# A change to a kernel

A Trainium2 kernel in raw Bass. Each change is traced through the code before it is run; then its result is given, and at the end why.

## The inputs

From the reference program:

~~~python
kernel_name = 'mk_gnn_ffn_d1_gnn_r8_e6a30b'
~~~

The reference program's inputs, by name, type and shape:

~~~text
x: float32 [6250, 256]
src: int32 [200000]
dst: int32 [200000]
L0_gnn_W: float32 [256, 256]
L0_gnn_b: float32 [256]
L0_ffn_W_gat: float32 [256, 16]
L0_ffn_att_src: float32 [4, 4]
L0_ffn_att_dst: float32 [4, 4]
L0_ffn_b_gat: float32 [16]
L0_ffn_ln_gamma: float32 [16]
L0_ffn_ln_beta: float32 [16]
L0_ffn_W1: float32 [4, 256, 512]
L0_ffn_b1: float32 [4, 512]
L0_ffn_W2: float32 [4, 512, 256]
L0_ffn_b2: float32 [4, 256]
L0_ffn_edge_index: int32 [2, 131072]
~~~

## The kernel

This version passes the check below. Parts that the changes do not touch are left out, as marked.

~~~python
import concourse.bass as bass
from concourse import mybir
from concourse.alu_op_type import AluOpType as ALU
from contextlib import ExitStack
F32 = mybir.dt.float32
BF16 = mybir.dt.bfloat16
I32 = mybir.dt.int32
ACT = mybir.ActivationFunctionType
AX = mybir.AxisListType
P = 128
KEY_BIAS = 0x10000000
FIELD = 0x1FFF
LOW_BITS = 7
# ... lines 14 to 56 left out
PLANS = {"first": sort_plan(FIRST_W, True), "second": sort_plan(SECOND_W, True), "route": sort_plan(ROUTE_W, False)}
WIDTHS = {"first": FIRST_W, "second": SECOND_W, "route": ROUTE_W}
TURNS = {net: [s for s in PLANS[net][0] if s[0] == "turn"] for net in PLANS}
def gnn_ffn_kernel(nc, x, src, dst, gnn_W, gnn_b, W_gat, att_src, att_dst, b_gat, ln_gamma, ln_beta,
                   W1, b1, W2, b2, edge_index, out):
    N, D = x.shape
# ... lines 63 to 65 left out
    HEADS = att_src.shape[0]
    FEAT = HEADS * EXP
# ... lines 68 to 73 stand in the diff
    NBP = NB + 1
    TAIL = N - (NB - 1) * P
# ... lines 76 to 81 left out
    assert sum(C_E) == E1
    WIN = 2
    G = WIN * P
    RING = 8
    PRING = 3
# ... lines 87 to 89 left out
    C_WINS = [-(-e // G) for e in C_E]
    C_STEPS = [w + NB - 1 for w in C_WINS]
    WIN_FROM, STEP_FROM = (0, C_WINS[0]), (0, C_STEPS[0])
    WINS, STEPS = sum(C_WINS), sum(C_STEPS)
# ... lines 94 to 105 left out
    CHT = 4
    NCH = NB // CHT
    REST = NB - NCH * CHT
    GW = -(-(E2 + P * MARKS) // (P * GG * NCH))
    HCOLS = E2_W
    TG = GW * GG * NCH
    BLOCK_WAITS = 9
    NS = FEAT + HEADS
    NC = NS + HEADS + 1
    ctx = ExitStack()
    with ctx:
        dram = lambda n, s, d=F32: nc.dram_tensor(n, s, d, kind="Internal").ap()
        brow_d = dram("brow_d", (3, WX), BF16)
# ... lines 119 to 125 stand in the diff
            return ctx.enter_context(nc.sbuf_tensor(name, shape, dt))
        def sem(name):
            return ctx.enter_context(nc.semaphore(name))
# ... lines 129 to 138 stand in the diff
        r_dst = big[:, o + E2_W:o + 2 * E2_W].bitcast(I32)
        o += 2 * E2_W
        key2 = big[:, o - 2 * E2_W:o - 2 * E2_W + TG + 1].bitcast(I32)
        raw_at = o
        edge_rows = big[:, raw_at:raw_at + 2 * FIRST_W + 2 * RAW_W[1]]
        ROWS_AT = (0, 2 * FIRST_W)
        rows_raw, cols_raw = [], []
        for c in range(CHUNKS):
            rows_raw.append(big[:, o:o + RAW_W[c]].bitcast(I32))
            cols_raw.append(big[:, o + (FIRST_W, RAW_W[1])[c]:o + (FIRST_W, RAW_W[1])[c] + RAW_W[c]].bitcast(I32))
            o += 2 * (FIRST_W, RAW_W[1])[c]
        tile_rows = [edge_rows[:, ROWS_AT[c]:ROWS_AT[c] + C_W[c]] for c in range(CHUNKS)]
        tile_cols = [edge_rows[:, ROWS_AT[c] + (FIRST_W, RAW_W[1])[c]:ROWS_AT[c] + (FIRST_W, RAW_W[1])[c] + C_W[c]].bitcast(I32)
                     for c in range(CHUNKS)]
        block_over = big[:, o:o + C_STEPS[1]]
        o += C_STEPS[1]
        dig_hi, dig_lo = big[:, o:o + HCOLS], big[:, o + HCOLS:o + 2 * HCOLS]
# ... lines 156 to 163 stand in the diff
                size *= d
            columns = big[:, area[0]:area[0] + size]
            area[0] += size
# ... lines 167 to 171 left out
        edge_ring = over(GG, GW, ROW)
        head_row = over(ROW)
# ... lines 174 to 187 left out
        nsum = over(NB, ROW)
        nw = [over(NB * FEAT) for _ in range(3)]
        nv = [over(NB) for _ in range(14)]
        score = [over(NB) for _ in range(EXP)]
# ... lines 192 to 198 stand in the diff
        mid = sb("mid", [P, RING * WIN * P])
        onehot = mid[:, :].rearrange("p (r t c) -> p r t c", r=RING, t=WIN)
        junk = sb("junk", [P, RAW_W[1]], BF16)
        yst = mid[:, :].rearrange("p (s n c) -> p s n c", s=2, n=CHT)
        step_iota = sb("step_iota", [P, C_STEPS[1]])
        xn = flat[:, 0:4 * D].rearrange("p (u c) -> p u c", u=2)
        xT = flat[:, 4 * D:8 * D].rearrange("p (u c) -> p u c", u=2)
        hst = flat[:, 8 * D:8 * D + 4 * DX].rearrange("p (u t c) -> p u t c", u=2, t=2)
        wraw = flat[:, 8 * D + 4 * DX:10 * D + 4 * DX].rearrange("p (k c) -> p k c", k=KC)
        wt = flat[:, 10 * D + 4 * DX:10 * D + 4 * DX + KC * WX].rearrange("p (k c) -> p k c", k=KC)
# ... lines 209 to 215 left out
        ones = sb("ones", [P, P])
# ... lines 217 to 226 left out
        wait_tab = late[0:1, 0:STEPS].bitcast(I32)
        ring_tab = late[32:33, 0:STEPS].bitcast(I32)
        node_tab = late[64:65, 0:STEPS].bitcast(I32)
# ... lines 230 to 234 left out
        table = late[:, CHT * KC * P:].rearrange("p (n f) -> p n f", f=ROW)
        small = sb("small", [P, 16])
        small_i = sb("small_i", [P, 5], I32)
        end_idx = sb("end_idx", [P, 64], I32)
        histo = sb("histo", [P, 3, 65])
        last_row = sb("last_row", [P, P])
        edge_idx = sb("edge_idx", [P, TG], I32)
        starts = sb("starts", [P, TG + 1])
        inside = sb("inside", [P, TG + 1])
        stats = sb("stats", [P, NBP, 6])
# ... lines 245 to 257 stand in the diff
        gpar = sb("gpar", [P, 3, FEAT])
        weights = sb("weights", [P, EXP * (KC * HID + FC * D)])
        w1s = weights[:, 0:EXP * KC * HID].rearrange("p (e k f) -> p e k f", e=EXP, k=KC)
        w2s = weights[:, EXP * KC * HID:].rearrange("p (e k f) -> p e k f", e=EXP, k=FC)
        b1s = sb("b1s", [P, EXP, FC])
        b2s = sb("b2s", [1, EXP, D])
# ... lines 264 to 270 left out
        head_i = sb("head_i", [P, 3], I32)
        ps = ctx.enter_context(nc.psum_tensor("ps", [P, 8 * 512], F32))
        bank = lambda b: ps[:, b * 512:(b + 1) * 512]
# ... lines 274 to 278 left out
        S = {}
        def s(name):
            if name not in S:
                S[name] = sem(name)
            return S[name]
# ... lines 284 to 287 left out
        consts = s("consts")
# ... lines 289 to 301 left out
        onehot_ready, step_done, step_added = s("onehot_ready"), s("step_done"), s("step_added")
        digits_in, digit_ready, digit_done = s("digits_in"), s("digit_ready"), s("digit_done")
        keys2_ready, keys2_stored, keys2_in = s("keys2_ready"), s("keys2_stored"), s("keys2_in")
# ... lines 305 to 311 stand in the diff
        xc_in, up_done, act_done, down_done, y_copied = (s("xc_in"), s("up_done"), s("act_done"),
                                                         s("down_done"), s("y_copied"))
# ... lines 314 to 322 left out
        stats_in, fin_step, fin_out = s("stats_in"), s("fin_step"), s("fin_out")
# ... lines 324 to 350 left out
        COST = {"low": 1.37, "high": 1.35, "flip": 0.5, "lay": 1.2, "tiles": 5.0, "keys": 4.0, "save": 0.3, "flags": 9.0}
        def place(entries, first, last):
            total = sum(COST.get(entry[0], 0.7) for _, entry in entries)
            where, at, spent = [], first, 0.0
            for net, entry in entries:
                at = max(at, first + int((last - first - 8) * spent / total))
# ... lines 357 to 375 left out
        for at, net, entry in SIDE:
# ... lines 377 to 390 left out
        def _(sp):
# ... lines 392 to 394 left out
            def load_x(m):
                a, b = X_PARTS[m], min(X_PARTS[m + 1], NB - 1)
                sp.dma_start(nodes3[:, a:b, 0:D], x[a * P:b * P, :].rearrange("(n p) c -> p n c", p=P)).then_inc(x_in[m], 16)
            load_x(0)
            sp.dma_start(wraw[:, :, :], gnn_W.rearrange("(k p) c -> p k c", p=P)).then_inc(w_in, 16)
            sp.dma_start(brow[:, 0, 0:D], gnn_b.rearrange("(a c) -> a c", a=1)).then_inc(w_in, 16)
            sp.dma_start(bcol[:, :], gnn_b.rearrange("(k p) -> p k", p=P), allow_slow_non_contiguous=True).then_inc(w_in, 16)
            sp.dma_start(wg[:, :, 0:FEAT], W_gat.rearrange("(k p) f -> p k f", p=P)).then_inc(wg_in, 16)
            for q, a in enumerate((att_src, att_dst)):
                sp.dma_start(att[:, q, :], a.rearrange("(o h) e -> o (h e)", o=1).to_broadcast([P, FEAT])).then_inc(wg_in, 16)
            load_x(1)
            sp.wait_ge(consts, 1)
            load_x(2)
            sp.dma_start(nodes3[0:TAIL, NB - 1, 0:D], x[(NB - 1) * P:N, :]).then_inc(x_in[2], 16)
# ... lines 409 to 415 left out
            for q, a in enumerate((b_gat, ln_gamma, ln_beta)):
                sp.dma_start(gpar[:, q, :], a.rearrange("(o f) -> o f", o=1).to_broadcast([P, FEAT])).then_inc(w2_in, 16)
# ... lines 418 to 427 left out
            def store_h(u, par):
                sp.wait_ge(h_copied, u + 1)
                sp.dma_start(h_u[:, bass.ds(u, 1), :, :].rearrange("p o t c -> p (o t) c"),
                             hst[:, par, :, :]).then_inc(h_stored[par], 16)
# ... lines 432 to 458 left out
            with sp.Fori(turn_over + 1, WINS // RING) as i:
                for j in range(RING):
                    note_window(i, j)
                    free_window(i * RING + j - RELEASE)
            for j in range(WINS % RING):
# ... lines 464 to 470 stand in the diff
            with sp.Fori(0, UNITS // 2) as i:
                for par in range(2):
                    store_xT(2 * i + par, par)
            store_xT(UNITS - 1, 0)
            for par in range(2):
                sp.wait_ge(xT_stored[par], 16 * (UNITS // 2 + 1 - par))
            def load_chunk(start, tiles):
                sp.dma_start(xc[:, 0:tiles, :], xT_d[:, bass.ds(start, tiles), :]).then_inc(xc_in, 16)
# ... lines 479 to 493 left out
            with sp.Fori(1, NCH) as i:
# ... lines 495 to 498 left out
            def load_final(q, j):
                sp.dma_start(fin_slot[j].rearrange("p t e c -> p t (e c)"),
                             y_d[bass.ds(q * 2 * P, 2 * P), :, :].rearrange("(t p) e c -> p t (e c)", p=P)).then_inc(fin_in[j], 16)
# ... lines 502 to 508 stand in the diff
                for j in range(FR):
                    store_final(i * FR + j)
                    load_final((i + 1) * FR + j, j)
            for j in range(FR):
                store_final(PAIRS - FR + j)
# ... lines 514 to 524 stand in the diff
            nc.gpsimd.affine_select(out=ident[:, :], in_=ident[:, :], compare_op=ALU.not_equal, fill=1.0, base=0,
                                    pattern=[[-1, P]], channel_multiplier=1).then_inc(consts, 1)
            nc.gpsimd.affine_select(out=tri[:, :], in_=tri[:, :], compare_op=ALU.is_ge, fill=0.0, base=0,
                                    pattern=[[1, P]], channel_multiplier=-1).then_inc(consts, 1)
            nc.gpsimd.memset(ones[:, :], 1.0).then_inc(consts, 1)
            nc.gpsimd.memset(zero_bf[:, :], 0.0).then_inc(consts, 1)
            nc.gpsimd.iota(iota_i[:, :], [[0, 1]], base=0, channel_multiplier=1).then_inc(consts, 1)
            nc.gpsimd.iota(iota_c[:, :], [[1, P]], base=0, channel_multiplier=0,
                           allow_small_or_imprecise_dtypes=True).then_inc(consts, 1)
            nc.gpsimd.iota(thr[:, :], [[-P, NBP]], base=0, channel_multiplier=0,
                           allow_small_or_imprecise_dtypes=True).then_inc(consts, 1)
            nc.gpsimd.iota(step_iota[:, :], [[1, C_STEPS[1]]], base=0, channel_multiplier=0,
                           allow_small_or_imprecise_dtypes=True).then_inc(consts, 1)
            nc.gpsimd.iota(mark_iota[:, :], [[1, ROUTE_MARKS]], base=0, channel_multiplier=ROUTE_MARKS).then_inc(consts, 1)
            nc.gpsimd.iota(node_iota[:, :], [[P, 64]], base=0, channel_multiplier=1,
                           allow_small_or_imprecise_dtypes=True).then_inc(consts, 1)
            nc.gpsimd.memset(ones_bf[:, :], 1.0).then_inc(consts, 1)
            def normalise(u):
                par = u % 2
                pool.wait_ge(norm1_ready, sum(2 * u >= a for a in NORM_PARTS[:-1]))
                if u >= 2:
# ... lines 546 to 552 stand in the diff
            nc.gpsimd.tensor_copy(brow_parts[:, 0, :], brow[:, 0, :]).then_inc(bias_ready, 1)
            pool.wait_ge(bias_ready, 1)
            nc.gpsimd.tensor_tensor(brow[:, 1, :], brow[:, 0, :], brow_parts[:, 0, :], ALU.subtract).then_inc(bias_ready, 1)
# ... lines 556 to 558 left out
            nc.gpsimd.tensor_tensor(brow[:, 0, :], brow[:, 1, :], brow_parts[:, 1, :], ALU.subtract).then_inc(bias_ready, 1)
# ... lines 560 to 565 left out
            for c in range(CHUNKS):
                pool.wait_ge(tiles_ready, c + 1)
                for w in range(C_WINS[c]):
# ... lines 569 to 571 left out
                    for t in range(WIN):
                        at = WIN * w + t
                        nc.gpsimd.indirect_dma_start(
                            gathered[:, n % RING, t, :], None, h_d[:, :],
                            bass.IndirectOffsetOnAxis(ap=tile_cols[c][:, at:at + 1], axis=0)).then_inc(rows_in[n % RING], 16)
            pool.wait_ge(table_stored, 16)
            pool.wait_ge(slot_ready, 1)
            nc.gpsimd.indirect_dma_start(
                head_row, None, tab_d[:, :], bass.IndirectOffsetOnAxis(ap=head_i[:, 0:1], axis=0)).then_inc(head_in, 16)
            def gather_block(i, g, first):
# ... lines 582 to 585 left out
                for q in range(GW):
                    nc.gpsimd.indirect_dma_start(
                        edge_ring[:, g, q, :], None, tab_d[:, :],
                        bass.IndirectOffsetOnAxis(ap=gat_slot[:, g, q:q + 1], axis=0)).then_inc(gat_in[g], 16)
# ... lines 590 to 597 left out
            for n in range(NB):
                nc.gpsimd.indirect_dma_start(
                    nsum[:, n, :], None, sums_d[:, :],
                    bass.IndirectOffsetOnAxis(ap=end_idx[:, n:n + 1], axis=0)).then_inc(node_sums_in, 16)
        @block.scalar
        def _(act):
            turns_done = [0]
            def turn_copies(net, cur, way):
# ... lines 606 to 608 left out
                if net == "first":
                    nc.scalar.activation(to[:, 0:256], bank(0)[:, 0:256], ACT.Copy).then_inc(turn_copied, 1)
# ... lines 611 to 615 left out
                if way == "F":
                    nc.scalar.activation(to[:, 1024:1024 + left], bank(7)[:, 0:left], ACT.Copy).then_inc(turn_copied, 1)
                else:
                    nc.scalar.activation(to[0:left, 1024:1152], bank(7)[0:left, 0:P], ACT.Copy).then_inc(turn_copied, 1)
            def count_signs(q):
                c, b = divmod(q, NBP)
                if q == 0 or q == NBP:
                    act.wait_ge(raw_in[c], 32 * (c + 1))
                    act.wait_ge(consts, 16)
# ... lines 625 to 628 left out
            def deviations(m):
                a, b = NORM_PARTS[m], NORM_PARTS[m + 1]
                act.wait_ge(var1_ready, m + 1)
                nc.scalar.activation(std[:, a:b], mv[:, a:b, 1], ACT.Sqrt).then_inc(std1_ready, 1)
            def copy_xT(u):
# ... lines 634 to 636 left out
                nc.scalar.activation(xT[:, u % 2, :], bank(4 + u % 2), ACT.Copy).then_inc(xT_ready, 1)
            def copy_h(u):
                par = u % 2
                act.wait_ge(h_done, u + 1)
                if u >= 2:
                    act.wait_ge(h_stored[par], 8 * (u - par))
                nc.scalar.activation(nodes3[:, 2 * u:2 * u + 2, D:DX], h_banks[par][:, :, DX:WX], ACT.Copy)
                nc.scalar.activation(hst[:, par, :, :], h_banks[par][:, :, 0:DX], ACT.Copy).then_inc(h_copied, 1)
# ... lines 645 to 650 left out
            act.wait_ge(wt_turned, 1)
            nc.scalar.activation(wt[:, :, 0:D], bank(7).rearrange("p (k c) -> p k c", k=KC), ACT.Copy)
# ... lines 653 to 659 stand in the diff
            for turn, (_, cur, way) in enumerate(TURNS["first"]):
                for u in UNIT_AT[turn]:
                    unit(u)
                    if signs_done < NBP:
# ... lines 664 to 668 left out
            assert signs_done == NBP
# ... lines 670 to 683 left out
            def rows_of_step(k):
# ... lines 685 to 693 left out
                nc.scalar.activation(step_rows[:, k % ROWS_RING, :], edge_rows[:, bass.ds(rows_at[k - load_start(k)], WIN)], ACT.Copy).then_inc(rows_ready, 1)
# ... lines 695 to 718 left out
            nc.scalar.activation(std[:, :], mv[:, :, 1], ACT.Sqrt).then_inc(std_ready, 1)
            def copy_xT2(u, par, first):
                act.wait_ge(xn2_turned, u + 1)
                if not first:
                    act.wait_ge(xT_stored[par], 8 * (u - par))
                nc.scalar.activation(xT[:, par, :], bank(4 + par), ACT.Copy).then_inc(xT2_ready, 1)
# ... lines 725 to 730 left out
            def expert_chunk(i, tiles, first, blocks):
                for e in range(EXP):
# ... lines 733 to 741 left out
                    nc.scalar.activation(yst[:, e % 2, 0:tiles, :].rearrange("p n c -> p (n c)"),
                                         ps[:, 1024:1024 + tiles * D], ACT.Copy).then_inc(y_copied, 1)
# ... lines 744 to 758 left out
        def _(pe):
            pe.wait_ge(consts, 4)
            pe.wait_ge(w_in, 48)
            for k in range(KC):
                for m in range(KC):
                    last = nc.tensor.transpose(bank(7)[:, (k * KC + m) * P:(k * KC + m + 1) * P],
                                               wraw[:, m, k * P:(k + 1) * P], ident[:, :])
# ... lines 766 to 780 stand in the diff
                pe.wait_ge(ready, u + 1)
                if not first:
                    pe.wait_ge(until, u - 1)
                for t in range(2 * KC):
                    last = nc.tensor.transpose(bank(4 + par)[:, t * P:(t + 1) * P], xn[:, par, t * P:(t + 1) * P], ident[:, :])
                last.then_inc(turned_x, 1)
            def multiply_h(u, par, first):
# ... lines 788 to 790 left out
                for t in range(2):
                    o = h_banks[par][:, t, 0:WX]
                    for k in range(KC):
                        at = (t * KC + k) * P
# ... lines 795 to 798 left out
            def turn(net, cur, way, lay=None):
# ... lines 800 to 807 left out
                for n, b in enumerate(order):
# ... lines 809 to 811 left out
                    rows = min(P, width - b * P)
# ... lines 813 to 818 left out
            def lay_steps(c, n):
                stage, half = LAYS[c][n]
                tab = ps_tab[c]
# ... lines 822 to 827 left out
                if stage == 0:
                    pe.wait_ge(sums_ready, (c + 1) * NBP)
                    nc.tensor.matmul(tab[0:NB, 0:1], signsum[:, c, 0:NB], ones[:, 0:1], start=True, stop=True)
                    nc.tensor.matmul(tab[0:NB, 1:2], signsum[:, c, 1:NBP], ones[:, 0:1], start=True, stop=True).then_inc(count_done, 1)
                elif stage == 1:
                    nc.tensor.matmul(tab[0:NB, 2:3], tri[0:NB, 0:NB], small[0:NB, 3:4], start=True, stop=True).then_inc(count_done, 1)
                elif stage == 2:
                    nc.tensor.matmul(tab[:, 0:b - a], ones[0:NB, :], over, start=True, stop=True).then_inc(steps_done, 1)
                else:
                    nc.tensor.matmul(tab[:, 0:b - a], split_all[0:NB, :], over, start=True, stop=True).then_inc(steps_done, 1)
# ... lines 838 to 851 left out
            pe.wait_ge(consts, 7)
            nc.tensor.matmul(ps_hist, zero_bf[:, :], zero_bf[:, 0:64], start=True, stop=False)
            pe.wait_ge(tab_ready, 1)
            def step(k):
                if k == STEP_FROM[1]:
                    pe.wait_ge(tab_ready, 2)
                windows = pe.value_load(wait_tab[0:1, k:k + 1], min_val=1, max_val=WINS)
                slot = pe.value_load(ring_tab[0:1, k:k + 1], min_val=0, max_val=(RING - 1) * WIN * DX)
                pe.wait_ge(onehot_ready, k + 1)
                if k >= PRING:
                    pe.wait_ge(step_added, k + 1 - PRING)
# ... lines 863 to 918 left out
            nc.tensor.transpose(bank(5)[:, NS:2 * NS], run_m[:, 0:P], ident[0:NS, 0:NS]).then_inc(runs_turned, 1)
# ... lines 920 to 925 left out
        def _(dve):
            V = nc.vector
            n = [0]
            def done(ins):
                n[0] += 1
                ins.then_inc(vec, 1)
                dve.wait_ge(vec, n[0])
# ... lines 933 to 977 left out
            def turn_end(net, cur, way):
                to = sortbuf[net][1 - cur]
                turns_done[0] += 1
                dve.wait_ge(turned, 2 * turns_done[0])
                if net == "first":
# ... lines 983 to 996 stand in the diff
            dve.wait_ge(raw_in[0], 32)
            dve.wait_ge(consts, 13)
            done(V.tensor_scalar(bits[:, :], iota_i[:, :], 1, None, ALU.bitwise_and))
            done(V.tensor_scalar(sign[:, :], bits[:, :], 2.0, -1.0, ALU.mult, ALU.add))
            V.tensor_scalar_add(thr[:, :], thr[:, :], 0.5).then_inc(consts, 1)
            V.memset(brow[:, 0, DX:WX], 0.0)
            V.memset(rows_raw[1][MORE:P, 1024:RAW_W[1]], 0x3FFF).then_inc(consts, 1)
# ... lines 1004 to 1022 left out
            def chunk_tiles(c):
                net = ("first", "second")[c]
                at = PLANS[net][1]
# ... lines 1026 to 1032 left out
            def lay_steps(c, n):
# ... lines 1034 to 1036 left out
                tab = ps_tab[c]
# ... lines 1038 to 1041 left out
                if stage == 0:
# ... lines 1043 to 1050 left out
                    done(V.tensor_tensor(small[0:NB, 6:7], small[0:NB, 9:10], small[0:NB, 8:9], ALU.subtract))
                    done(V.tensor_tensor(small[0:NB, 3:4], small[0:NB, 6:7], small[0:NB, 5:6], ALU.add))
                    dve.sem_inc(steps_ready, 1)
                    done(V.tensor_scalar(split_all[0:NB, :], ones[0:NB, :], small[0:NB, 5:6], None, ALU.mult))
                elif stage == 1:
                    done(V.tensor_copy(small[0:NB, 4:5], tab[0:NB, 2:3]))
                    done(V.tensor_scalar(block_over[0:NB, 0:C_STEPS[c]], step_iota[0:NB, 0:C_STEPS[c]], small[0:NB, 4:5], None, ALU.is_ge))
# ... lines 1058 to 1064 stand in the diff
                    done(V.scalar_tensor_tensor(out=w, in0=step_iota[:, a:b], scalar=1.0, in1=tab[:, 0:b - a], op0=ALU.mult, op1=ALU.subtract))
                    done(V.tensor_scalar(w, w, float(C_WINS[c] - 1), float(WIN_FROM[c]), ALU.min, ALU.add))
                    V.tensor_scalar_add(wait_tab[:, k], w[0:1, :], 1.0)
                    V.tensor_scalar(row_tab[:, k], w[0:1, :], float(WIN), float(ROWS_AT[c] - WIN * WIN_FROM[c]), ALU.mult, ALU.add)
                    done(V.tensor_copy(ring_tab[:, k], w[32:33, :]))
                    done(V.tensor_scalar(ring_tab[:, k], ring_tab[:, k], RING - 1, None, ALU.bitwise_and))
                    done(V.tensor_scalar(ring_tab[:, k], ring_tab[:, k], float(WIN * DX), None, ALU.mult))
# ... lines 1072 to 1075 left out
                else:
# ... lines 1077 to 1079 left out
                    if b == C_WINS[c]:
                        end = WIN_FROM[c] + b
                        done(V.memset(free_tab[:, end - 1:end], STEP_FROM[c] + C_STEPS[c]))
# ... lines 1083 to 1085 left out
            def attention_weights():
                dve.wait_ge(wg_in, 48)
                for q in range(2):
                    done(V.tensor_tensor(att_w[:, :, :], wg[:, :, 0:FEAT], att[:, q, :].unsqueeze(1).to_broadcast([P, KC, FEAT]), ALU.mult))
                    last = V.tensor_reduce(wg[:, :, FEAT + q * HEADS:FEAT + (q + 1) * HEADS],
                                           att_w[:, :, :].rearrange("p k (h e) -> p k h e", h=HEADS), axis=AX.X, op=ALU.add)
# ... lines 1092 to 1101 stand in the diff
                V.tensor_scalar_add(mv[:, a:b, 1], mv[:, a:b, 1], EPS).then_inc(var1_ready, 1)
            def deviations(m):
                a, b = NORM_PARTS[m], NORM_PARTS[m + 1]
                dve.wait_ge(std1_ready, m + 1)
                V.reciprocal(rstd[:, a:b], std[:, a:b]).then_inc(norm1_ready, 1)
# ... lines 1107 to 1124 left out
            for at, which in enumerate(FIRST_STEPS):
                if at == 16:
                    dve.wait_ge(x_in[0], 16)
                    done(tile_stats(range(STAT_FIRST)))
                    for b in range(STAT_FIRST):
                        last = V.bn_aggr(mv[:, b, :], stats[:, b, :])
                    done(last)
# ... lines 1132 to 1137 stand in the diff
                    turn_begin()
                    first_gap(gap)
# ... lines 1140 to 1145 left out
            V.tensor_scalar(dig_hi[:, 0:E2_W].bitcast(I32), r_dst, 7, None, ALU.logical_shift_right)
            done(V.tensor_scalar(dig_lo[:, 0:E2_W].bitcast(I32), r_dst, P - 1, None, ALU.bitwise_and))
            V.tensor_scalar(dig_hi[:, 0:E2_W], dig_hi[:, 0:E2_W].bitcast(I32), -1.0, None, ALU.mult)
# ... lines 1149 to 1155 stand in the diff
                V.memset(s0[:, E2_W:T_W["route"]], KEY_BIAS | 0x63FFDFFF)
                done(V.scalar_tensor_tensor(out=r_src, in0=r_dst, scalar=14, in1=r_src,
                                            op0=ALU.logical_shift_left, op1=ALU.bitwise_or))
                V.tensor_scalar(s0[:, 0:E2_W], r_src, KEY_BIAS | 0x2000, None, ALU.bitwise_or)
                marks = s0[0:MORE, E2_W:E2_W + ROUTE_MARKS]
                done(V.scalar_tensor_tensor(out=marks, in0=mark_iota[0:MORE, :], scalar=14, in1=mark_iota[0:MORE, :],
                                            op0=ALU.logical_shift_left, op1=ALU.bitwise_or))
                done(V.tensor_scalar(marks, marks, KEY_BIAS, None, ALU.bitwise_or))
                done(V.tensor_scalar(f0, f0, sign[:, 0:1], None, ALU.mult))
            def route_flags():
                dve.wait_ge(keys2_in, 16)
                V.tensor_scalar(head_i[:, 1:2], key2[:, 0:1], 14 + 7, 63, ALU.logical_shift_right, ALU.bitwise_and)
                V.tensor_scalar(head_i[:, 2:3], key2[:, 0:1], 14, P - 1, ALU.logical_shift_right, ALU.bitwise_and)
                V.tensor_scalar(head_i[:, 0:1], key2[:, 0:1], 14, FIELD, ALU.logical_shift_right, ALU.bitwise_and)
# ... lines 1170 to 1176 stand in the diff
            def spread(k):
                dve.wait_ge(rows_ready, k + 1)
                if k >= RING:
                    dve.wait_ge(step_done, k + 1 - RING)
                V.scalar_tensor_tensor(out=onehot[:, k % RING, :, :], in0=ps_iota.unsqueeze(1).to_broadcast([P, WIN, P]),
# ... lines 1182 to 1188 stand in the diff
                    dve.wait_ge(step_added, k)
# ... lines 1190 to 1209 stand in the diff
                    kind = entry[0]
                    if kind == "begin":
# ... lines 1212 to 1224 left out
                        dve.sem_inc(keys2_ready, 1)
                    elif kind == "flags":
# ... lines 1227 to 1244 stand in the diff
            dve.wait_ge(digit_done, HCOLS + 1)
            counts, last_counts, ends_at = histo[:, 0, :], histo[:, 1, :], histo[:, 2, 0:64]
# ... lines 1247 to 1249 left out
            done(V.tensor_copy(last_counts[:, 1:65], ps_tab[1][:, 0:64]))
            def normalise(u, par, first):
# ... lines 1252 to 1258 stand in the diff
            for par in range(2):
                normalise(par, par, True)
            with dve.Fori(1, UNITS // 2) as i:
                for par in range(2):
                    normalise(2 * i + par, par, False)
# ... lines 1264 to 1266 left out
            done(V.tensor_tensor(ends_at, counts[:, 1:65], counts[:, 0:64], ALU.subtract))
# ... lines 1268 to 1285 left out
            def router_block(i, g, more):
# ... lines 1287 to 1292 left out
                rows = edge_ring[:, g, :, :]
                dve.wait_ge(gat_in[g], (i + 1) * (16 * GW))
                if more:
                    V.tensor_copy(gat_slot[:, g, :], edge_idx[:, bass.ds((k + GG) * GW, GW)]).then_inc(slot_ready, 1)
# ... lines 1297 to 1310 left out
                V.tensor_tensor(expo[:, :, HEADS:2 * HEADS], m_run[:, 0:GW, :], m_run[:, 1:GW + 1, :], ALU.subtract).then_inc(block_expo, 1)
# ... lines 1312 to 1324 left out
                V.tensor_copy(carry_sum, rows[:, GW - 1, 0:NS]).then_inc(block_summed, 1)
                assert waits[0] == BLOCK_WAITS
            dve.wait_ge(table_stored, 16)
# ... lines 1328 to 1341 left out
            V.tensor_tensor(run_e[:, 1, :], run_m[:, 0:P], run_m[:, 1:P + 1], ALU.subtract).then_inc(run_expo, 1)
# ... lines 1343 to 1366 left out
            V.tensor_tensor(shares[:, 1, :, :], m_carried, m_node, ALU.subtract).then_inc(share_expo, 1)
# ... lines 1368 to 1412 left out
            V.tensor_tensor(nv[12], nv[12], nv[0], ALU.subtract).then_inc(d_ready, 1)
# ... lines 1414 to 1421 left out
            def combine(q, j, n_in, rows, tiles):
                dve.wait_ge(fin_in[j], 16 * n_in)
                for e in range(EXP):
# ... lines 1425 to 1431 stand in the diff
                for j in range(FR):
                    combine(i * FR + j, j, i + 1, P, 2)
            combine(PAIRS, 0, PAIRS // FR + 1, TAIL, 1)
# ... lines 1435 to 1452 left out
~~~

## The check

Each version is built for the chip and then run in the instruction-level simulator with its race detector on. The run must end, and the outputs must be finite and agree with the reference within bounds. A version can fail by a data race, a semaphore race, a deadlock, NaN or inf, wrong values, a read of memory that it has not written, or a refusal by the build. The simulator fills memory that was never written with NaN and refuses most reads of bytes that still belong to an earlier tile.

## Change 1, to the kernel above

~~~diff
--- before.py
+++ after.py
@@ -68,6 +68,7 @@
     ROW = FEAT + 2 * HEADS
     DX = D + ROW
     WX = DX + ROW
+    NX = DX + 6
     KC = D // P
     FC = HID // P
     NB = -(-N // P)
@@ -119,7 +120,7 @@
         keys2_d = dram("keys2_d", (P * ROUTE_W,), I32)
         h_d = dram("h_d", (NBP * P, DX))
         xT_d = dram("xT_d", (P, NBP, KC * P))
-        tab_d = dram("tab_d", (NBP * P, ROW))
+        tab_d = dram("tab_d", (P * NBP, ROW))
         y_d = dram("y_d", (NB * P, EXP, D))
         sums_d = dram("sums_d", (P * TG, ROW))
         def sb(name, shape, dt=F32):
@@ -129,10 +130,11 @@
         BLOCKS = {net: -(-WIDTHS[net] // P) for net in WIDTHS}
         T_W = {net: BLOCKS[net] * P for net in WIDTHS}
         SORT_AREA = max(2 * T_W["route"] + 2 * E2_W + FIRST_W * 2 + 2 * RAW_W[1] + C_STEPS[1] + 2 * HCOLS + STEPS, 11460)
-        big = sb("big", [P, NBP * DX + SORT_AREA])
-        nodes = big[:, 0:NBP * DX]
-        nodes3 = nodes.rearrange("p (n c) -> p n c", c=DX)
-        o = NBP * DX
+        big = sb("big", [P, NBP * NX + SORT_AREA])
+        nodes = big[:, 0:NBP * NX]
+        nodes3 = nodes.rearrange("p (n c) -> p n c", c=NX)
+        node_stats = nodes3[:, :, DX:NX]
+        o = NBP * NX
         sortbuf = {net: [big[:, o:o + T_W[net]], big[:, o + T_W["route"]:o + T_W["route"] + T_W[net]]] for net in T_W}
         o += 2 * T_W["route"]
         r_src = big[:, o:o + E2_W].bitcast(I32)
@@ -156,8 +158,8 @@
         o += 2 * HCOLS
         block_base = big[:, o:o + STEPS]
         o += STEPS
-        assert o <= NBP * DX + SORT_AREA
-        area = [NBP * DX]
+        assert o <= NBP * NX + SORT_AREA
+        area = [NBP * NX]
         def over(*shape):
             size = 1
             for d in shape:
@@ -192,7 +194,7 @@
         rank = [over(NB) for _ in range(EXP)]
         den = over(NB, HEADS)
         gate = over(EXP, NB)
-        assert area[0] <= NBP * DX + SORT_AREA
+        assert area[0] <= NBP * NX + SORT_AREA
         gathered = sb("gathered", [P, RING, WIN, DX])
         flat = gathered[:, :, :, :].rearrange("p r t c -> p (r t c)")
         hidden = flat[:, 0:2 * FC * CHT * P].rearrange("p (s f c) -> p s f c", s=2, f=FC)
@@ -245,13 +247,11 @@
         mv = sb("mv", [P, NBP, 2])
         std = sb("std", [P, NBP])
         rstd = sb("rstd", [P, NBP])
-        nmr = sb("nmr", [P, NBP])
         brow = mid[0:1, 1216:1216 + 2 * WX].rearrange("p (a c) -> p a c", a=2)
         brow_parts = late[0:1, 0:3 * WX // 2].bitcast(BF16).rearrange("p (a c) -> p a c", a=3)
         bias3 = sb("bias3", [3, WX], BF16)
         ones_bf = sb("ones_bf", [3, P], BF16)
         bcol = sb("bcol", [P, KC])
-        wg_sum = sb("wg_sum", [P, ROW])
         wg = sb("wg", [P, KC, ROW])
         att_w = sb("att_w", [P, KC, FEAT])
         att = sb("att", [P, 2, FEAT])
@@ -305,7 +305,7 @@
         hist_copied, hist_summed = s("hist_copied"), s("hist_summed")
         xn2_ready, xn2_turned, xT2_ready = s("xn2_ready"), s("xn2_turned"), s("xT2_ready")
         xT_stored = [s("xT_stored0"), s("xT_stored1")]
-        wg_ready = s("wg_ready")
+        wg_ready, wg_summed = s("wg_ready"), s("wg_summed")
         table_ready, table_stored, ends_ready = s("table_ready"), s("table_stored"), s("ends_ready")
         slot_ready, gathers_begun = s("slot_ready"), s("gathers_begun")
         gat_in = [s(f"gat_in{g}") for g in range(GG)]
@@ -464,7 +464,7 @@
                 note_window(WINS // RING, j)
                 free_window(WINS - WINS % RING + j - RELEASE)
             sp.wait_ge(table_ready, 1)
-            sp.dma_start(tab_d.rearrange("(n p) f -> p n f", p=P), table[:, :, :]).then_inc(table_stored, 16)
+            sp.dma_start(tab_d.rearrange("(p n) f -> p n f", p=P), table[:, :, :]).then_inc(table_stored, 16)
             def store_xT(u, par):
                 sp.wait_ge(xT2_ready, u + 1)
                 sp.dma_start(xT_d[:, bass.ds(2 * u, 2), :], xT[:, par, :].rearrange("p (t c) -> p t c", t=2)).then_inc(xT_stored[par], 16)
@@ -502,7 +502,7 @@
             def store_final(q):
                 sp.wait_ge(fin_step, 2 * EXP * (q + 1))
                 sp.dma_start(out[bass.ds(q * 2 * P, 2 * P), :].rearrange("(t p) c -> p t c", p=P),
-                             nodes[:, bass.ds(q * 2 * DX, 2 * DX)].rearrange("p (t c) -> p t c", t=2)[:, :, 0:D]).then_inc(fin_out, 16)
+                             nodes[:, bass.ds(q * 2 * NX, 2 * NX)].rearrange("p (t c) -> p t c", t=2)[:, :, 0:D]).then_inc(fin_out, 16)
             for j in range(FR):
                 load_final(j, j)
             with sp.Fori(0, PAIRS // FR - 1) as i:
@@ -514,11 +514,11 @@
                 if j == 0:
                     sp.dma_start(fin_slot[0][0:TAIL, 0, :, :], y_d[(NB - 1) * P:N, :, :]).then_inc(fin_in[0], 16)
             sp.wait_ge(fin_step, (2 * PAIRS + 1) * EXP)
-            sp.dma_start(out[(NB - 1) * P:N, :], nodes[0:TAIL, (NB - 1) * DX:(NB - 1) * DX + D]).then_inc(fin_out, 16)
+            sp.dma_start(out[(NB - 1) * P:N, :], nodes[0:TAIL, (NB - 1) * NX:(NB - 1) * NX + D]).then_inc(fin_out, 16)
             sp.wait_ge(fin_out, 16 * (PAIRS + 1))
         @block.gpsimd
         def _(pool):
-            nc.gpsimd.memset(nodes[:, (NB - 1) * DX:NBP * DX], 0.0).then_inc(consts, 1)
+            nc.gpsimd.memset(nodes[:, (NB - 1) * NX:NBP * NX], 0.0).then_inc(consts, 1)
             nc.gpsimd.memset(ident[:, :], 0.0).then_inc(consts, 1)
             nc.gpsimd.memset(tri[:, :], 1.0).then_inc(consts, 1)
             pool.wait_ge(consts, 3)
@@ -546,7 +546,7 @@
                     pool.wait_ge(xn_turned, u - 1)
                 for t in range(2):
                     b = 2 * u + t
-                    last = nc.gpsimd.tensor_scalar(xn[:, par, t * D:(t + 1) * D], nodes[:, b * DX:b * DX + D],
+                    last = nc.gpsimd.tensor_scalar(xn[:, par, t * D:(t + 1) * D], nodes[:, b * NX:b * NX + D],
                                                    mv[:, b, 0:1], rstd[:, b:b + 1], ALU.subtract, ALU.mult)
                 last.then_inc(xn_ready, 1)
             pool.wait_ge(wt_copied, 1)
@@ -653,7 +653,6 @@
             act.wait_ge(wt_turned, 2)
             nc.scalar.activation(wt[:, :, D:DX], bank(6)[:, 0:KC * ROW].rearrange("p (k c) -> p k c", k=KC), ACT.Copy)
             nc.scalar.activation(brow[0:1, 0, D:DX], bank(6)[0:1, KC * ROW:(KC + 1) * ROW], ACT.Copy)
-            nc.scalar.activation(wg_sum[:, :], bank(6)[:, (KC + 1) * ROW:(KC + 2) * ROW], ACT.Copy)
             nc.scalar.activation(wt[:, :, DX:WX], wg[:, :, :], ACT.Copy).then_inc(wt_copied, 1)
             deviations(0)
             signs_done = EARLY_SIGNS
@@ -766,15 +765,16 @@
             last.then_inc(wt_turned, 1)
             pe.wait_ge(consts, 6)
             pe.wait_ge(wg_ready, 1)
+            for m in range(KC):
+                last = nc.tensor.matmul(bank(6)[:, 0:ROW], ones[:, :], wg[:, m, :], start=(m == 0), stop=(m == KC - 1))
+            last.then_inc(wg_summed, 1)
+            pe.wait_ge(wg_ready, 2)
             for k in range(KC):
                 for m in range(KC):
                     nc.tensor.matmul(bank(6)[:, k * ROW:(k + 1) * ROW], wraw[:, m, k * P:(k + 1) * P], wg[:, m, :],
                                      start=(m == 0), stop=(m == KC - 1))
             for m in range(KC):
-                nc.tensor.matmul(bank(6)[0:1, KC * ROW:(KC + 1) * ROW], bcol[:, m:m + 1], wg[:, m, :], start=(m == 0), stop=(m == KC - 1))
-            for m in range(KC):
-                last = nc.tensor.matmul(bank(6)[:, (KC + 1) * ROW:(KC + 2) * ROW], ones[:, :], wg[:, m, :],
-                                        start=(m == 0), stop=(m == KC - 1))
+                last = nc.tensor.matmul(bank(6)[0:1, KC * ROW:(KC + 1) * ROW], bcol[:, m:m + 1], wg[:, m, :], start=(m == 0), stop=(m == KC - 1))
             last.then_inc(wt_turned, 1)
             pe.wait_ge(wt_copied, 1)
             def turn_x(u, par, ready, turned_x, first, until):
@@ -983,14 +983,9 @@
                     done(V.tensor_copy(to[:, 256:512], bank(1)[:, 0:256]))
                 dve.wait_ge(turn_copied, turns_done[0])
             def layer_stats():
-                PER = 10
-                with dve.Fori(0, NBP // PER) as i:
-                    for b in range(PER):
-                        V.bn_stats(stats[:, bass.ds(i * PER + b, 1), :].rearrange("p o s -> p (o s)"),
-                                   nodes[:, bass.ds((i * PER + b) * DX, D)]).then_inc(stats_in, 1)
-                dve.wait_ge(stats_in, NBP)
+                dve.wait_ge(stats_in, C_STEPS[1] + 1)
                 for b in range(NBP):
-                    last = V.bn_aggr(mv[:, b, :], stats[:, b, :])
+                    last = V.bn_aggr(mv[:, b, :], node_stats[:, b, :])
                 done(last)
                 done(V.tensor_scalar_add(mv[:, :, 1], mv[:, :, 1], EPS))
                 dve.sem_inc(var_ready, 1)
@@ -1058,7 +1053,7 @@
                     dve.sem_inc(steps_ready, 1)
                 elif stage == 2:
                     V.tensor_scalar(block_base[:, k], tab[:, 0:b - a], float(P), None, ALU.mult)
-                    done(V.tensor_scalar(node_tab[:, k], tab[64:65, 0:b - a], float(DX), None, ALU.mult))
+                    done(V.tensor_scalar(node_tab[:, k], tab[64:65, 0:b - a], float(NX), None, ALU.mult))
                     dve.sem_inc(steps_ready, 1)
                 elif stage == 3:
                     w = window_of[:, 0:b - a]
@@ -1092,10 +1087,14 @@
                     if q == 0:
                         done(last)
                 last.then_inc(wg_ready, 1)
+            def centre_weights():
+                dve.wait_ge(wg_summed, 1)
+                V.scalar_tensor_tensor(out=wg[:, :, :], in0=bank(6)[:, 0:ROW].unsqueeze(1).to_broadcast([P, KC, ROW]), scalar=-1.0 / D,
+                                       in1=wg[:, :, :], op0=ALU.mult, op1=ALU.add).then_inc(wg_ready, 1)
             def tile_stats(tiles):
                 last = None
                 for b in tiles:
-                    last = V.bn_stats(stats[:, b, :], nodes[:, b * DX:b * DX + D])
+                    last = V.bn_stats(stats[:, b, :], nodes[:, b * NX:b * NX + D])
                 return last
             def variances(m):
                 a, b = NORM_PARTS[m], NORM_PARTS[m + 1]
@@ -1132,6 +1131,8 @@
                     variances(0)
                 if at == 20:
                     attention_weights()
+                if at == 23:
+                    centre_weights()
                 if at == 24:
                     deviations(0)
                 if which[0] == "turn":
@@ -1149,7 +1150,6 @@
             V.tensor_scalar(dig_lo[:, 0:E2_W], dig_lo[:, 0:E2_W].bitcast(I32), -1.0, None, ALU.mult)
             V.tensor_scalar(last_row[:, :], ones[:, :], ident[:, P - 1:P], None, ALU.mult)
             V.tensor_scalar_add(digit_axis[:, :], iota_c[:, :], 0.5).then_inc(digits_in, 1)
-            done(V.scalar_tensor_tensor(out=nmr[:, :], in0=mv[:, :, 0], scalar=-1.0, in1=rstd[:, :], op0=ALU.mult, op1=ALU.mult))
             def route_keys():
                 f0 = sortbuf["route"][0]
                 s0 = f0.bitcast(I32)
@@ -1170,7 +1170,11 @@
                 done(V.tensor_scalar(edge_idx[:, :], key2[:, 0:TG], FIELD, None, ALU.bitwise_and))
                 V.tensor_copy(head_node[:, :], head_i[:, 1:3])
                 V.tensor_scalar_min(head_i[:, 0:1], head_i[:, 0:1], N - 1)
-                V.tensor_scalar_min(edge_idx[:, :], edge_idx[:, :], N - 1)
+                done(V.tensor_scalar_min(edge_idx[:, :], edge_idx[:, :], N - 1))
+                for at, low in ((head_i[:, 0:1], head_i[:, 1:2]), (edge_idx[:, :], starts[:, 0:TG].bitcast(I32))):
+                    done(V.tensor_scalar(low, at, P - 1, None, ALU.bitwise_and))
+                    done(V.tensor_scalar(at, at, LOW_BITS, None, ALU.logical_shift_right))
+                    done(V.scalar_tensor_tensor(out=at, in0=low, scalar=float(NBP), in1=at, op0=ALU.mult, op1=ALU.add))
                 done(V.tensor_scalar(key2, key2, 13, 1, ALU.logical_shift_right, ALU.bitwise_and))
                 V.tensor_copy(inside[:, :], key2)
                 done(V.tensor_scalar(starts[:, :], key2, -1.0, 1.0, ALU.mult, ALU.add))
@@ -1182,7 +1186,10 @@
                                        scalar=block_base[:, k:k + 1],
                                        in1=step_rows[:, k % ROWS_RING, :].unsqueeze(2).to_broadcast([P, WIN, P]),
                                        op0=ALU.add, op1=ALU.is_equal).then_inc(onehot_ready, 1)
-            nodes_at = [None]
+            nodes_at, last_col = [None], [None]
+            def block_stats(k):
+                dve.wait_ge(step_added, k + 1)
+                V.bn_stats(nodes[:, bass.ds(last_col[0] + DX, 6)], nodes[:, bass.ds(last_col[0], D)]).then_inc(stats_in, 1)
             def add_step(k):
                 dve.wait_ge(step_done, k + 1)
                 if k:
@@ -1190,20 +1197,19 @@
                 if starts_load(k):
                     n = load_count(k)
                     nodes_at[:] = nc.values_load_multi_w_load_instructions(
-                        node_tab[0:1, k:k + n], engines=(mybir.EngineType.DVE,), min_val=0, max_val=NB * DX,
+                        node_tab[0:1, k:k + n], engines=(mybir.EngineType.DVE,), min_val=0, max_val=NB * NX,
                         skip_runtime_bounds_check_because="a step's block is one of the NBP blocks")[1]
                 col = nodes_at[k - load_start(k)]
+                if k > STEP_FROM[1]:
+                    dve.wait_ge(stats_in, k - STEP_FROM[1] + 1)
                 V.tensor_tensor(nodes[:, bass.ds(col, DX)], nodes[:, bass.ds(col, DX)], ps_step[k % PRING], ALU.add).then_inc(step_added, 1)
+                last_col[0] = col
             def over_features(a):
                 return a.unsqueeze(2).to_broadcast([P, NBP, ROW])
-            def over_nodes(a):
-                return a.unsqueeze(1).to_broadcast([P, NBP, ROW])
             own = nodes3[:, :, D:DX]
-            shift = mid[:, 0:NBP * ROW].rearrange("p (n f) -> p n f", f=ROW)
             dve.wait_ge(h_copied, UNITS)
             done(V.tensor_copy(ps_iota, iota_c[:, :]))
-            done(V.tensor_tensor(shift, over_features(nmr[:, :]), over_nodes(wg_sum[:, :]), ALU.mult))
-            done(V.tensor_tensor(own, own, shift, ALU.subtract))
+            V.bn_stats(node_stats[:, NB, :], nodes3[:, NB, 0:D]).then_inc(stats_in, 1)
             done(V.tensor_tensor(own, own, over_features(std[:, :]), ALU.mult))
             for k in range(STEPS):
                 for net, entry in DVE_AT[k]:
@@ -1227,18 +1233,19 @@
                         route_flags()
                     else:
                         sort_step(net, entry)
+                if k - PRING > STEP_FROM[1]:
+                    block_stats(k - PRING - 1)
                 spread(k)
                 if k >= PRING:
                     add_step(k - PRING)
             for k in range(STEPS - PRING, STEPS):
+                block_stats(k - 1)
                 add_step(k)
-            dve.wait_ge(step_added, STEPS)
+            block_stats(STEPS - 1)
             layer_stats()
-            done(V.tensor_tensor(table[:, :, :], over_features(mv[:, :, 0]), over_nodes(wg_sum[:, :]), ALU.mult))
-            done(V.tensor_tensor(table[:, :, :], own, table[:, :, :], ALU.subtract))
             dve.wait_ge(std_ready, 1)
             done(V.reciprocal(rstd[:, :], std[:, :]))
-            V.tensor_tensor(table[:, :, :], table[:, :, :], over_features(rstd[:, :]), ALU.mult).then_inc(table_ready, 1)
+            V.tensor_tensor(table[:, :, :], own, over_features(rstd[:, :]), ALU.mult).then_inc(table_ready, 1)
             dve.sem_inc(slot_ready, 1)
             for g in range(GG):
                 V.tensor_copy(gat_slot[:, g, :], edge_idx[:, g * GW:(g + 1) * GW]).then_inc(slot_ready, 1)
@@ -1252,7 +1259,7 @@
                 if not first:
                     dve.wait_ge(xn2_turned, u - 1)
                 for t in range(2):
-                    last = V.tensor_scalar(xn[:, par, t * D:(t + 1) * D], nodes[:, bass.ds((2 * u + t) * DX, D)],
+                    last = V.tensor_scalar(xn[:, par, t * D:(t + 1) * D], nodes[:, bass.ds((2 * u + t) * NX, D)],
                                            mv[:, bass.ds(2 * u + t, 1), 0:1].rearrange("p a b -> p (a b)"),
                                            rstd[:, bass.ds(2 * u + t, 1)], ALU.subtract, ALU.mult)
                 last.then_inc(xn2_ready, 1)
@@ -1425,7 +1432,7 @@
                     for t in range(tiles):
                         if e:
                             dve.wait_ge(fin_step, q * 2 * EXP + (e - 1) * tiles + t + 1)
-                        x1 = nodes[0:rows, bass.ds((2 * q + t) * DX, D)]
+                        x1 = nodes[0:rows, bass.ds((2 * q + t) * NX, D)]
                         V.scalar_tensor_tensor(out=x1, in0=fin_slot[j][0:rows, t, e, :], scalar=gate[0:rows, e, bass.ds(2 * q + t, 1)],
                                                in1=x1, op0=ALU.mult, op1=ALU.add).then_inc(fin_step, 1)
             with dve.Fori(0, PAIRS // FR) as i:
~~~

### Trace

1. Hunks in order.
- Constants: `NX = DX + 6`.
- `tab_d`: same size, row order turned to p-major.
- `big`: node stride NX; `node_stats` is columns DX:NX of each block; both asserts and `area` move along.
- `nmr` and `wg_sum` go; semaphore `wg_summed` is added.
- SP: table store, `store_final` and the tail store are re-addressed.
- Pool: tail memset and `normalise` take NX.
- ACT: the `wg_sum` copy goes.
- PE: a column-sum group on bank 6, then a wait for `wg_ready` 2.
- DVE: `layer_stats` only aggregates; `node_tab` is scaled by NX; `centre_weights` at step 23; index remap in `route_flags`; `block_stats`; a new wait in `add_step`; shift arithmetic removed; table formed in one multiply.

2. Algebra. `centre_weights` writes wg + (-1/D)·colsum. Its sum over D is then zero, so a mean contributes nothing. Own columns: xn·wg_c = rstd·(x·wg_c), and times `std` gives x·wg_c. The message part is gnn_W·wg_c and the bias is bcol·wg_c, both multiplied after `wg_ready` 2. The final own is x1·wg_c = (x1-mean)·wg_c; times rstd it equals the old table. The attention columns sit in wg before centring, since `attention_weights` fills FEAT:ROW at 20. The values agree up to rounding.

3. Handshake on wg and bank 6. PE waits `wg_ready` 1, issues KC=2 matmuls into `bank(6)[:, 0:ROW]`, and the last one increments `wg_summed`. The Trainium skill (TensorE) states that matmuls complete in program order, so both reads of wg are over. DVE then reads bank 6 and wg and writes wg, bringing `wg_ready` to 2. PE waits 2 before it rewrites bank 6. ACT reads bank 6 only after `wt_turned` 2. No overlap. `ones` is the sixth `consts` increment and PE waits 6. The DVE operands are one PSUM and one SBUF tensor, both in quadrant 0, with an fp32 SBUF output in the same layout as in1. That is legal, with only one PSUM input. Each start=True group finishes before the next begins.

4. Does the second wait close a cycle? DVE at 23 waits for PE; PE before that needs `w_in`, `consts`, `wg_ready` 1. At 24 DVE waits `std1_ready`, which ACT gives after `wt_copied`, after `wt_turned` 2, after `wg_ready` 2 from step 23. That order is sound. A turn at 20 to 22 would deadlock, because PE would sit at `wg_ready` 2 while DVE waits for `turned`. The plan's lines are left out. A turn transposes 128-wide blocks, and seven levels of a bitonic sort inside 128 already cost 1+2+...+7 = 28 steps, so a first turn before 24 looks unlikely. A small doubt remains.

5. Counting `stats_in`. One increment comes from block NB before the loop. Write F = STEP_FROM[1]. At loop k with k-3 > F, `block_stats(k-4)` runs: first k = F+4, giving step F; the last, k = STEPS-1, gives STEPS-5. The tail loop k = STEPS-3, -2, -1 gives STEPS-4, -3, -2; the closing call gives STEPS-1. That is C_STEPS[1] calls, total C_STEPS[1]+1, the value `layer_stats` waits for. `add_step(k)` for k > F waits k-F+1: one, plus calls F..k-1 = k-F. Met exactly, with no deadlock. All increments and waits are on DVE, so no other increment can satisfy them.

6. Does `last_col` match? `block_stats(k-4)` precedes `add_step(k-3)` in the same trip, so `last_col[0]` is the column from `add_step(k-4)`. At a batch boundary the reload sits inside `add_step`, after the old register's last use. The wait `step_added >= k+1` covers the add whose columns are read. The next add waits for the statistics, so the read-then-write on the same block is ordered, and two statistics writes of one block are separated by that same wait. The removed wait `step_added, STEPS` is replaced by that in `block_stats(STEPS - 1)`.

7. Bounds. The largest column is NB*NX; plus DX plus 6 is NBP*NX, exactly the width of `nodes`. `node_tab` times NX is an exact small integer. The `nodes` accesses with `bass.ds` in `store_final`, `normalise` and `combine` use NX, and the output slice keeps 0:D.

8. Is every `node_stats` block written before `bn_aggr`? Block NB is written up front, from zeros that Pool's memset put there (`consts` was waited at 13). The others need at least one second-chunk step. C_STEPS = windows + NB - 1 is the number of pairs of a merge walk, and `tri` with `is_ge` counts ended blocks, so surplus steps fall on NB. A block lacking edges in chunk 1 could get no step and stay NaN; whether column 5 of `small` forces a step is in lines left out. With thousands of edges over blocks of 128 nodes, an empty one is improbable. The last statistics of a block follow its last add, as `col` never decreases within the chunk.

9. Table remap. Node v = n*128 + p sits in `table[p, n]`; the store puts it in row p*NBP + n. The code takes low = v & 127, at = v >> 7, then low*NBP + at, the same row. It is exact in fp32 and inside P*NBP. Clamping to N-1 precedes the split. `head_i[:, 1:2]` is scratch only after `head_node` copied it: the intervening `done(...)` waits on a later instruction of the same DVE queue, strict FIFO by the Trainium skill (TensorE, queue depths). `starts` is overwritten afterwards by `done(V.tensor_scalar(starts...` behind further waits. Each of the three remap operations is wrapped in `done`, so no stale read on DVE.

10. Removed `done` of `nmr`: did it fence `dig_hi`, `last_row` or `digit_axis`? The next emitted DVE compute instruction is `done(V.tensor_copy(ps_iota, ...))`, which gives the same fence. Only definitions and the wait on `h_copied` lie between.

11. Table write. It now comes after `done(V.reciprocal(rstd...` and reads own and rstd, both finished. `table_ready` rides on it. Writing later than before cannot reach an earlier reader. Removing `shift` only frees writes to `mid`.

12. Space. Growth is 24 bytes per block against 4 per block for `nmr` and 4*ROW for `wg_sum`, under about 1 KiB net; the total cannot be formed. `bn_stats` takes D = 256 values into 6 columns, the shape already used.

13. Weighing: no certain fault. Small doubts are a turn before step 23, an empty block, and the space. The riskiest new access is `block_stats` reading and writing a block between adds, closed by `dve.wait_ge(stats_in, k - STEP_FROM[1] + 1)` and `step_added, k + 1`. The forecast is a pass.

Verdict before the run: it passes the check (chance of passing: 85 in 100).

### Result

The version passed the check. It also gave the right result on a Trainium2 chip.

## Why change 1 passed

A near version failed with a data race:

~~~text
RaceCondition: Single-core race (core 0)
WRITE(big) without proper synchronization with prior op READ(big) which is DVE instruction #1502, but this WRITE is only synchronized with DVE instructions through #1500.
Prior Instruction I-57797 : DVE BNStats out=[dt.float32@big_set:R[DVE_tmp_57802][[25760, 128], [1, 6]]] in=[dt.float32@big_set:R[DVE_tmp_57787][[25760, 128], [1, 256]]]  update:S[stats_in]++1
Current Instruction I-57804 : DVE TensorTensor out=[dt.float32@big_set:R[DVE_tmp_57807][[25760, 128], [1, 280]]] in=[dt.float32@big_set:R[DVE_tmp_57807][[25760, 128], [1, 280]], dt.float32@ps_set+2048:[[4096, 128], [1, 280]]] op=AluOpType.add  update:S[step_added]++1
~~~

From that version to this one (the hunks that bear on the fault; 4 others are left out):

~~~diff
--- before.py
+++ after.py
@@ -1189,5 +1188,6 @@
                                        op0=ALU.add, op1=ALU.is_equal).then_inc(onehot_ready, 1)
             nodes_at, last_col = [None], [None]
-            def block_stats():
+            def block_stats(k):
+                dve.wait_ge(step_added, k + 1)
                 V.bn_stats(nodes[:, bass.ds(last_col[0] + DX, 6)], nodes[:, bass.ds(last_col[0], D)]).then_inc(stats_in, 1)
             def add_step(k):
@@ -1202,5 +1202,5 @@
                 col = nodes_at[k - load_start(k)]
                 if k > STEP_FROM[1]:
-                    block_stats()
+                    dve.wait_ge(stats_in, k - STEP_FROM[1] + 1)
                 V.tensor_tensor(nodes[:, bass.ds(col, DX)], nodes[:, bass.ds(col, DX)], ps_step[k % PRING], ALU.add).then_inc(step_added, 1)
                 last_col[0] = col
@@ -1234,11 +1234,13 @@
                     else:
                         sort_step(net, entry)
+                if k - PRING > STEP_FROM[1]:
+                    block_stats(k - PRING - 1)
                 spread(k)
                 if k >= PRING:
                     add_step(k - PRING)
             for k in range(STEPS - PRING, STEPS):
+                block_stats(k - 1)
                 add_step(k)
-            dve.wait_ge(step_added, STEPS)
-            block_stats()
+            block_stats(STEPS - 1)
             layer_stats()
             dve.wait_ge(std_ready, 1)
~~~

The easiest place to break is the running statistics between two adds. The BNStats reads D columns of `nodes` at `last_col[0]`, and the next add may write the same block. Both run on DVE, yet the checker wants a semaphore wait there.

The near version issued `block_stats()` directly before the `V.tensor_tensor` of `add_step`. The message names that pair: the add's WRITE of `big` is synchronized only through DVE instruction #1500, while the BNStats READ is #1502. The passing code puts `dve.wait_ge(stats_in, k - STEP_FROM[1] + 1)` before the add. Block NB gives one increment and steps F to k-1 (F = `STEP_FROM[1]`) give k-F, so the wait covers the last BNStats exactly.

The call also moves ahead of `spread(k)`, before the wait inside `add_step`. `block_stats` therefore has its own `dve.wait_ge(step_added, k + 1)`, so its read follows the add it measures. Both versions write the six statistics columns beside the DX columns of the add.

The rule comes from the message: program order on one engine does not synchronize the pair. The Trainium skill (VectorE) measures only the same-engine read-after-write as unsafe. Whether this write-after-read does harm on a chip is not run. Centring is safe through `wg_summed` and the second `wg_ready`.

The trace in hindsight. The forecast was right. Steps 5 and 6 decided it: they recount `stats_in` and order each BNStats against the adds on both sides. The recount holds: C_STEPS[1] calls plus one, and k-F+1 before each add after step F. Step 4 rested on left-out plan lines and a guess about sort turns; the result settles that nothing deadlocks between DVE steps 20 and 23. Step 8 guessed that every block gets a second-chunk step; the correct outputs settle it for these inputs only. Step 12 could not form the space total; the build accepted it.

To carry over. When an instruction that reads a block is slipped between in-place updates of that block on the same engine, check for a semaphore wait both after the preceding update and before the next one, and recount the increments for the first and last trips.
